# A change to a kernel

A Trainium2 kernel in raw Bass. Each change is traced through the code before it is run; then its result is given, and at the end why.

## The inputs

From the reference program:

~~~python
kernel_name = 'mk_vit_tower_d2_tok_img768_r4_e685b1'
~~~

The reference program's inputs, by name, type and shape:

~~~text
x: float32 [16, 3, 96, 96]
L0_tok_W_proj: float32 [192, 768]
L0_tok_b_proj: float32 [192]
L0_tok_g_in: float32 [768]
L0_tok_g_out: float32 [192]
L0_attn_W_in: float32 [768, 192]
L0_attn_W_conv: float32 [384, 1, 4]
L0_attn_b_conv: float32 [384]
L0_attn_W_dt: float32 [384, 384]
L0_attn_b_dt: float32 [384]
L0_attn_A_log: float32 [384, 16]
L0_attn_D_skip: float32 [384]
L0_attn_W_B: float32 [16, 384]
L0_attn_W_C: float32 [16, 384]
L0_attn_W_out: float32 [192, 384]
L0_ffn_router_w: float32 [192, 8]
L0_ffn_router_b: float32 [8]
L0_ffn_w1: float32 [8, 192, 512]
L0_ffn_w2: float32 [8, 192, 512]
L0_ffn_w3: float32 [8, 512, 192]
L1_attn_w_qkv: float32 [192, 576]
L1_attn_w_proj: float32 [192, 192]
L1_ffn_input_ids: int32 [1, 512]
L1_ffn_gate_w: float32 [192, 8]
L1_ffn_gate_bias: float32 [8]
L1_ffn_w1: float32 [8, 192, 768]
L1_ffn_w2: float32 [8, 768, 192]
L1_ffn_w3: float32 [8, 192, 768]
L1_ffn_w1s: float32 [192, 768]
L1_ffn_w2s: float32 [768, 192]
L1_ffn_w3s: float32 [192, 768]
~~~

## The kernel

This version passes the check below. Parts that the changes do not touch are left out, as marked.

~~~python
from contextlib import ExitStack
import concourse.bass as bass
import numpy as np
from concourse import mybir
ALU = mybir.AluOpType
ACT = mybir.ActivationFunctionType
F32 = mybir.dt.float32
BF16 = mybir.dt.bfloat16
AX_X = mybir.AxisListType.X
ds = bass.ds
B, CH, IMG, PATCH = 16, 3, 96, 16
SIDE = IMG // PATCH
S = SIDE * SIDE
T = B * S
PD = PATCH * PATCH * CH
D = 192
P = 128
TP = 96
NT = T // TP
KP, KC = 96, D // 96
HB = B // 2
TH = HB * S
# ... lines 23 to 27 left out
E = 8
# ... lines 29 to 41 left out
SLOTS = P
CHUNK = 256
ROW = 512
TAGGED = ROW + 4
# ... lines 46 to 52 stand in the diff
TAB = "natural_log_exp_and_others"
class Layer:
    def __init__(self, hid, top, shared):
        self.hid, self.top, self.shared = hid, top, shared
        self.chunks = hid // CHUNK
        self.first = -(-T // SLOTS) if shared else 0
        self.routed = (top * T + E * (SLOTS - 1)) // SLOTS
        self.tiles = self.first + self.routed
        self.experts = E + shared
        self.start = self.first + (3 if shared else 4)
        self.a, self.b, self.d = 2 * hid, hid, hid // P * D
        self.cols = self.a + self.b + self.d
LAYERS = (Layer(512, 1, 0), Layer(768, 2, 1))
def group_tokens(g):
    return min(GT, T - g * GT)
def build(nc, a, out):
    with ExitStack() as ctx:
        def sb(name, shape, dt=F32):
            return ctx.enter_context(nc.sbuf_tensor(name, shape, dt))
        sems = {}
        def sem(name):
            if name not in sems:
                sems[name] = ctx.enter_context(nc.semaphore(name))
            return sems[name]
        class Chain:
            def __init__(self, eng, name):
                self.eng, self.s, self.n = eng, sem(name), 0
            def __call__(self, ins, lag=0):
                self.n += 1
                ins.then_inc(self.s, 1)
                if self.n > lag:
                    self.eng.wait_ge(self.s, self.n - lag)
        ps = ctx.enter_context(nc.psum_tensor("ps", [P, 8, 512], F32))
# ... lines 86 to 94 left out
        L0, L1 = LAYERS
        X0, Y0 = 0, (L1.experts - 1) * L1.cols
        big = sb("big", [P, Y0 + L0.experts * L0.cols])
        wex = (big[:, Y0:], big[:, 0:Y0 + L1.cols])
        wpair = [wex[n].bitcast(BF16).rearrange("p (e c w) -> p e c w", e=LAYERS[n].experts, w=2) for n in range(2)]
        wflat = [wex[n].bitcast(BF16).rearrange("p (e c) -> p e c", e=LAYERS[n].experts) for n in range(2)]
        wf32 = [wex[n].rearrange("p (e c) -> p e c", e=LAYERS[n].experts) for n in range(2)]
        land = sb("land", [P, 2, L1.a // 2])
        o = X0
        def carve(cols, rows=P):
            nonlocal o
            o += cols
            return big[0:rows, o - cols:o]
# ... lines 108 to 144 left out
        at = o
# ... lines 146 to 150 left out
        at = o
# ... lines 152 to 158 left out
        kT = carve(HA * T).rearrange("p (a t) -> p a t", a=HA)
        vaug = carve(NG * NH * 32).rearrange("p (g h d) -> p g h d", g=NG, h=NH)
        zm = carve(2 * HA * P).rearrange("p (r a m) -> p r a m", r=2, a=HA)
        pT = carve(3 * HG * GT).rearrange("p (r f) -> p r f", r=3)
        qbd = carve(2 * HA * HG * GT).rearrange("p (r a j t) -> p r a j t", r=2, a=HA, j=HG)
        assert o <= Y0 + L0.experts * L0.cols
# ... lines 165 to 176 stand in the diff
                self.hf = carve(2 * CHUNK).rearrange("p (r c) -> p r c", r=2)
                self.hb = carve(2 * CHUNK).bitcast(BF16).rearrange("p (r w c) -> p r w c", r=2, w=2)
# ... lines 179 to 187 stand in the diff
        rb = sb("rb", [TP, 2, E])
        cst = sb("cst", [TP, 8 + EXP_MAX + E * E + L1.tiles + 2 * NT])
        first = cst[:, 0:8]
        steps = cst[:, 8:8 + EXP_MAX]
        before = cst[:, 8 + EXP_MAX:8 + EXP_MAX + E * E].rearrange("p (e f) -> p e f", e=E)
        numbers = cst[:, 8 + EXP_MAX + E * E:]
        places = cst[:, 8 + EXP_MAX + E * E + L1.tiles:].rearrange("p (k n) -> p k n", k=2)
        tri = sb("tri", [TP, 2, TP], BF16)
        identb = sb("identb", [P, P], BF16)
# ... lines 197 to 199 left out
        tag_w = sb("tag_w", [P, 2])
        rs = sb("rs", [TP, 4, NT])
        slotf = sb("slotf", [TP, NT])
        te_pairs = sb("te_pairs", [TP, 24])
        slot = sb("slot", [TP, 2, 2, NT], mybir.dt.uint32)
        chosen = sb("chosen", [TP, NT, E], BF16)
# ... lines 206 to 216 stand in the diff
            return ap[:, n * TH:(n + 1) * TH]
        def mo_bank(i):
            if i < NT // 2:
                return ps[0:TP, 4 + i // 2, i % 2 * 256:i % 2 * 256 + D]
            return ps[0:TP, i - NT // 2, 0:D]
# ... lines 222 to 230 stand in the diff
            for n in range(start):
                step(n, n % 2)
            rounds = (lay.tiles - start - 3) // 2
            with eng.Fori(0, rounds) as i:
                for t in range(2):
                    step(2 * i + (start + t), (start + t) % 2)
            for n in range(start + 2 * rounds, lay.tiles):
                step(n, n % 2)
        @block.sync
        def _(sp):
            def load(dst, name, key=None):
                sp.dma_start(dst, a[name]).then_inc(sem("ld_" + (key or name)), 16)
            load(wp, "wp")
            load(gin[:], "gin")
            for n in range(2):
                sp.dma_start(xT[:, :, n * TH:(n + 1) * TH], a["xT"][:, :, n * TH:(n + 1) * TH]).then_inc(
# ... lines 247 to 257 left out
            pieces = 0
            def load_whole(L, e):
# ... lines 260 to 262 left out
                done = sem(f"ld_ex{(L * E + e) % 4}")
                sp.dma_start(dst[:, 0:lay.a], src[:, 0:lay.a]).then_inc(done, 16)
                sp.dma_start(dst[:, lay.a + lay.b:], src[:, 2 * lay.a:]).then_inc(done, 16)
            def load_landing(L, e):
                nonlocal pieces
                lay = LAYERS[L]
                for n in range(2):
                    ge(sp, sem("land_used"), pieces - 1)
                    sp.dma_start(land[:, n, 0:lay.b], a[f"ex{L}"][e][:, lay.a + n * lay.b:lay.a + (n + 1) * lay.b]).then_inc(
# ... lines 272 to 278 stand in the diff
                    load_whole(L, e)
                for e in numbers:
                    load_landing(L, e)
# ... lines 282 to 288 left out
            load(tri[:], "tri", "wr")
            load(identb[:], "identb", "wr")
            load_experts(0, range(E))
            sp.wait_ge(sem("mo_mm"), NT)
            load_experts(1, range(early))
            clear(1)
# ... lines 295 to 308 stand in the diff
                sp.dma_start(out[i * TP:(i + 1) * TP, :], h[:, i, :]).then_inc(sem("stored"), 16)
            sp.wait_ge(sem("stored"), 16 * NT)
        @block.tensor
        def _(pe):
            def mm(o_, l, r, start, stop):
                return nc.tensor.matmul(o_, l, r, start=start, stop=stop)
# ... lines 315 to 433 left out
            def experts(L):
                lay, t = LAYERS[L], tl[L]
                CH = lay.chunks
                split = [(0, 1), (2, 1), (0, 0)]
                def turn_x(n, par):
                    if L == 1 and isinstance(n, int) and n in (lay.first, lay.first + 1):
                        pe.wait_ge(sem("ld_sorted"), 32)
                    else:
                        other = 16 if L == 1 and (not isinstance(n, int) or n > lay.first) else 0
                        pe.wait_ge(sem(f"ld_xt{L}_{par}"), 8 * n + (16 - 8 * par - other))
                    ge(pe, sem(f"xT_done{L}"), n)
# ... lines 445 to 457 left out
                def gate_up(n, par, c, e):
                    q, r = CH * n + c, (CH * par + c) % 2
                    if c == 0:
                        ge(pe, sem(f"xT_done{L}"), n + 1)
                    ge(pe, sem(f"silu_done{L}"), q - 1)
                    ge(pe, sem(f"up_done{L}"), q - 1)
                    o_ = ps[:, r, 0:2 * CHUNK]
# ... lines 465 to 470 left out
                def turn_h(q, r):
                    ge(pe, sem(f"h_split{L}"), q + 1)
                    ge(pe, sem(f"hT_done{L}"), q - 1)
# ... lines 474 to 478 left out
                def down(q, r, n, par, c, e):
                    ge(pe, sem(f"hT_done{L}"), q + 1)
                    if c == 0:
                        ge(pe, sem(f"o_done{L}"), n - 1)
                    at = lay.a + lay.b
# ... lines 484 to 491 left out
                def expert(n):
                    if isinstance(n, int):
                        if n not in known:
                            known[n] = 0 if n < lay.first else pe.value_load(
                                tei[0:1, L, 0, n:n + 1], min_val=0, max_val=lay.experts - 1)
                        return known[n]
                    return None
                def four(n):
                    word = pe.value_load(tei[0:1, L, 1, ds(n - 2, 1)], min_val=0, max_val=lay.experts ** 4 - 1)
                    digits = []
                    for _ in range(3):
                        digits.append(pe.snap(word % lay.experts))
# ... lines 504 to 512 stand in the diff
                    else:
                        if par == lay.start % 2:
                            in_loop[:] = four(n)
                        at = 2 + (par - lay.start) % 2
                        recent = [in_loop[at], in_loop[at - 1], in_loop[at - 2]]
                    e = recent[0]
                    pe.wait_ge(sem("land_used"), 2 * e + 2 * (1 + L * E))
                    for c in range(CH):
                        q = CH * n + c
                        gate_up(n, par, c, e)
                        if c == 0 and not (isinstance(n, int) and n == lay.tiles - 1):
                            turn_x(n + 1, 1 - par)
                        if not isinstance(n, int) or q >= 2:
                            turn_h(q - 2, (CH * par + c) % 2)
                        if not isinstance(n, int) or q >= 3:
                            back = -((c - 3) // CH)
# ... lines 529 to 535 stand in the diff
                        turn_h(q, q % 2)
                    n = q // CH
                    down(q, q % 2, n, n % 2, q % CH, expert(n))
            transposes(xn, 1)
# ... lines 540 to 562 left out
            def scores(g, aa):
                G, n = group_tokens(g), HA * g + aa
                pe.wait_ge(sem("kbd_done"), aa + 1)
                ge(pe, sem("max_done"), n - 1)
# ... lines 567 to 569 left out
            def minus_maxima(g):
                G = group_tokens(g)
                pe.wait_ge(sem("max_done"), HA * (g + 1))
                ge(pe, sem("qbd_done"), g)
# ... lines 574 to 576 left out
            def scores_turned(g, aa):
                G, n = group_tokens(g), HA * g + aa
                pe.wait_ge(sem("qbd_done"), g + 1)
                ge(pe, sem("p_done"), n - 2)
                mm(ps[0:G, 2 + n % 3, 0:HG * GT].rearrange("p (j t) -> p j t", j=HG)[:, :, 0:G],
                   kT[:, aa, g * GT:g * GT + G], qbd[:, g % 2, aa, :, 0:G], True, True).then_inc(sem("st_mm"), 1)
            def weighted(g, aa):
                G, n = group_tokens(g), HA * g + aa
                pe.wait_ge(sem("p_done"), n + 1)
                if aa == 0:
                    ge(pe, sem("yu_done"), g)
# ... lines 588 to 591 left out
            def spread_sums(g):
                G = group_tokens(g)
                pe.wait_ge(sem("yu_done"), g + 1)
                ge(pe, sem("sums_read"), g)
# ... lines 596 to 624 left out
        def _(act):
# ... lines 626 to 674 left out
            for u in range(UNITS):
# ... lines 676 to 689 left out
                if u in c_units:
# ... lines 691 to 693 left out
                    for n in range(k * QUAD, (k + 1) * QUAD):
                        act.wait_ge(sem("c_mm"), n + 1)
                        nc.scalar.activation(Cb[:, n % NS, :], ps[:, 4 + n % 2, 0:TH],
                                             ACT.Copy).then_inc(sem("cb_ready"), 1)
            def experts(L):
# ... lines 699 to 705 stand in the diff
                    if isinstance(n, int) and (n >= lay.tiles or L == 1 and n in (lay.first, lay.first + 1)):
                        return
                    act.dma_start(t.xt[:, par, :].bitcast(F32), tile(x_rows, n)).then_inc(sem(f"ld_xt{L}_{par}"), 16)
                def turned_x(n, par):
                    act.wait_ge(sem(f"tx_mm{L}"), n + 1)
# ... lines 711 to 718 stand in the diff
                    nc.scalar.activation(t.hT[:, r].rearrange("p k m -> p (k m)"),
# ... lines 720 to 726 stand in the diff
                    act.dma_start(xs_d[L][0:T, 0:ROW // 2].rearrange("(n p) c -> p n c", p=TP),
                                  t.row[:, :, 0:ROW].bitcast(F32)).then_inc(sem(f"in_order{L}"), 16)
                    nc.scalar.activation(t.rows[:, 1, :, 0:ROW], t.row[:, :, 0:ROW], ACT.Copy).then_inc(sem("row_twice"), 1)
                    act.wait_ge(sem(f"in_order{L}"), 16)
# ... lines 731 to 738 left out
                def step(n, par):
                    for c in range(CH):
                        q, r = CH * n + c, (CH * par + c) % 2
                        act.wait_ge(sem(f"gu_mm{L}"), q + 1)
                        ge(act, sem(f"h_split{L}"), q - 1)
                        nc.scalar.activation(t.gs[:, r, :], ps[:, r, 0:CHUNK], ACT.Silu).then_inc(sem(f"silu_done{L}"), 1)
                        if c == 0 and not (isinstance(n, int) and n == lay.tiles - 1):
# ... lines 746 to 762 stand in the diff
            experts(0)
            act.preload_act_table_set(TAB)
            act.wait_ge(sem("d_mm0"), L0.tiles)
# ... lines 766 to 784 left out
            def outputs(g):
                G = group_tokens(g)
                act.wait_ge(sem("pv_mm"), HA * (g + 1))
                ge(act, sem("yT_done"), g - 1)
# ... lines 789 to 791 left out
            for g in range(NG):
# ... lines 793 to 795 left out
                for n in range(HA * g, HA * (g + 1)):
                    act.wait_ge(sem("st_mm"), n + 1)
                    ge(act, sem("pv_mm"), n - 2)
# ... lines 799 to 809 left out
            experts(1)
        @block.gpsimd
        def _(pool):
# ... lines 813 to 835 stand in the diff
                lay, t = LAYERS[L], tl[L]
                pool.wait_ge(sem(f"cleared{L}"), 16)
                pool.wait_ge(sem(f"rows{L}"), 1)
                pool.wait_ge(sem(f"slots{L}"), 1)
                for k in range(lay.top):
                    for i in range(NT):
                        PV.indirect_dma_start(out=xs_d[L], out_offset=bass.IndirectOffsetOnAxis(
                            ap=slot[:, L, k, i:i + 1], axis=0), in_=t.rows[:, k, i, :].bitcast(F32),
                            in_offset=None).then_inc(sem(f"sorted{L}"), 16)
                pool.wait_ge(sem(f"sorted{L}"), 16 * lay.top * NT)
                if L == 0:
                    return
# ... lines 848 to 861 stand in the diff
            PV.memset(xpad[:, :, :, 0:CONV - 1], 0.0).then_inc(sem("pads_clear"), 1)
            PV.memset(dA_flat.rearrange("p (b t) -> p b t", t=S)[:, :, 0:1], 0.0).then_inc(sem("rings_clear"), 1)
            for e in range(1, SPLIT_EARLY):
                split(0, e)
            for u in range(UNITS - 1):
# ... lines 867 to 871 left out
                PV.tensor_tensor(w, w, Cb[:, q * QUAD:(q + 1) * QUAD, :], ALU.mult).then_inc(sem("prod_done"), 1)
            for e in range(SPLIT_EARLY, SPLIT_MID):
                split(0, e)
# ... lines 875 to 883 stand in the diff
            PV.memset(zm, 0.0)
# ... lines 885 to 901 stand in the diff
            V = nc.vector
            V.memset(eps_tile[:], EPS).then_inc(sem("consts"), 1)
            dve.wait_ge(sem("ld_wp"), 16)
            dve.wait_ge(sem("ld_gin"), 16)
            for k in range(PK):
                last = V.tensor_scalar(wp[:, k, :], wp[:, k, :], gin[:, k:k + 1], None, ALU.mult)
# ... lines 908 to 910 left out
            for i in range(NT):
                dve.wait_ge(sem("tok_mm"), i + 1)
                V.scalar_tensor_tensor(h[:, i, :], ps[0:TP, i, 0:D], ssq[:, 1, i:i + 1], bproj[:], ALU.mult,
                                       ALU.add).then_inc(sem("tok_y"), 1)
# ... lines 915 to 917 left out
            def norm(L, update):
# ... lines 919 to 929 left out
                for i in range(NT):
                    V.tensor_scalar(xn[:, i, :], h[:, i, :], mv[:, i, 0:1], rstd[:, i:i + 1], ALU.subtract,
                                    ALU.mult).then_inc(sem("ln_xn"), 1)
# ... lines 933 to 935 left out
            def convolve(c):
                dve.wait_ge(sem("in_x"), 2 * c + 2)
                cv = cacc[:, c, :].rearrange("p (b t) -> p b t", b=B)
                for j in range(CONV):
# ... lines 940 to 944 left out
                    else:
                        V.scalar_tensor_tensor(cv, tap, wconv[:, c, j:j + 1], cv, ALU.mult,
                                               ALU.add).then_inc(sem("conv_done"), 1)
            for n in range(2 * DC):
                c, hf = n // 2, n % 2
                dve.wait_ge(sem("in_mm"), n + 1)
                V.tensor_copy(xpad[:, c, hf * HB:(hf + 1) * HB, CONV - 1:],
                              ps[:, 4 + n % 4, 0:TH].rearrange("p (b t) -> p b t", b=HB)).then_inc(sem("in_x"), 1)
# ... lines 953 to 962 left out
            V.tensor_tensor(bcp[64:96], bcr[64:96], bcm[64:96], ALU.subtract).then_inc(sem("bc_split"), 1)
            def low_steps(c):
                dve.wait_ge(sem("dt_mm"), c + 1)
                V.tensor_scalar(two(dtb[:, c, :]), ps[:, 2 + 2 * c:4 + 2 * c, 0:TH], bdt[:, c:c + 1], EXP_SAFE,
                                ALU.add, ALU.min).then_inc(sem("dt_min"), 1)
            def steps_of(c):
                dve.wait_ge(sem("dt_ln"), c + 1)
                V.scalar_tensor_tensor(two(dtb[:, c, :]), ps[:, 2 + 2 * c:4 + 2 * c, 0:TH], bdt[:, c:c + 1],
                                       two(dtb[:, c, :]), ALU.add, ALU.max).then_inc(sem("dt_ready"), 1)
# ... lines 972 to 976 left out
            def scan(u):
# ... lines 978 to 980 left out
                V.tensor_tensor_scan(w, dA[:, u % DECAY].rearrange("p q t -> p (q t)"), w, 0.0, ALU.mult,
                                     ALU.add).then_inc(sem("scan_done"), 1)
            def skip_and_gate(g):
                hf, c = g // DC, g % DC
                dve.wait_ge(sem("y_mm"), NQ * (g + 1))
                V.scalar_tensor_tensor(half(yz[:, c, :], hf), half(xc[:, c, :], hf), dskip[:, c:c + 1],
                                       ps[:, 6 + g % 2, 0:TH], ALU.mult, ALU.add).then_inc(sem("y_evac"), 1)
                dve.wait_ge(sem("y_evac"), g + 1)
                V.tensor_tensor(half(yz[:, c, :], hf), half(yz[:, c, :], hf), half(zs[:, c, :], hf),
                                ALU.mult).then_inc(sem("yz_ready"), 1)
            for u in range(UNITS + 1):
                if u < UNITS:
# ... lines 993 to 995 left out
                    for v in (2 * u, 2 * u + 1):
                        dve.wait_ge(sem("b_mm"), v + 1)
                        x2 = half(dtx[:, c, :], hf).unsqueeze(1).to_broadcast([P, 2, TH])
                        V.tensor_tensor(work[:, u % WORK, 2 * (v % 2):2 * (v % 2) + 2],
                                        ps[:, 2 * (v % 2):2 * (v % 2) + 2, 0:TH], x2,
                                        ALU.mult).then_inc(sem("dbx_done"), 1)
# ... lines 1002 to 1013 left out
            V.tensor_tensor(w, w, Cb[:, NS - QUAD:NS, :], ALU.mult).then_inc(sem("last_prod"), 1)
# ... lines 1015 to 1018 left out
            def rows(L):
                r, half_row = tl[L].row, ROW // 2
                dve.wait_ge(sem("ln_xn"), NT * (2 * L + 2))
                link(V.tensor_copy(r[:, :, 0:D], xn[:]))
                link(V.tensor_tensor(r[:, :, half_row:half_row + D], xn[:], r[:, :, 0:D], ALU.subtract))
                V.tensor_copy(r[:, :, D:half_row], r[:, :, P:D])
                V.tensor_copy(r[:, :, half_row + D:ROW], r[:, :, half_row + P:half_row + D]).then_inc(sem(f"rows{L}"), 1)
# ... lines 1026 to 1053 stand in the diff
                        up_ps = ps[:, r, CHUNK:2 * CHUNK]
                        dve.wait_ge(sem(f"silu_done{L}"), q + 1)
                        if L == 1:
                            V.tensor_scalar(t.up[:, r, :], up_ps, LIMIT, -LIMIT, ALU.min,
                                            ALU.max).then_inc(sem(f"up_done{L}"), 1)
                            dve.wait_ge(sem(f"up_done{L}"), q + 1)
                        if L == 1:
                            V.scalar_tensor_tensor(t.hf[:, r, :], t.gs[:, r, :], SILU_LIMIT, t.up[:, r, :], ALU.min,
                                                   ALU.mult).then_inc(sem(f"h_made{L}"), 1)
                            dve.wait_ge(sem(f"h_made{L}"), q + 1)
                        else:
                            V.tensor_tensor(t.hf[:, r, :], up_ps, t.gs[:, r, :], ALU.mult).then_inc(sem(f"up_done{L}"), 1)
                            dve.wait_ge(sem(f"up_done{L}"), q + 1)
                        ge(dve, sem(f"th_mm{L}"), q - 1)
                        V.tensor_copy(t.hb[:, r, 0, :], t.hf[:, r, :]).then_inc(sem(f"h_high{L}"), 1)
# ... lines 1069 to 1075 stand in the diff
                                read_tags(n + 1, 1 - par)
                        back = -((c - 3) // CH)
                        if (c - 3) % CH == CH - 1 and not (isinstance(n, int) and n < back):
# ... lines 1079 to 1087 stand in the diff
                return ap.unsqueeze(2).to_broadcast([TP, NT, E])
            def bcast_e(ap):
                return ap.unsqueeze(1).to_broadcast([TP, NT, E])
            def pick(dst, value, top, tmp, best):
                link(V.tensor_tensor(tmp, value, top, ALU.is_ge))
# ... lines 1093 to 1098 left out
            def choose(L, picks):
                if len(picks) == 1:
                    V.tensor_copy(chosen[:], picks[0]).then_inc(sem(f"chosen{L}"), 1)
                else:
                    V.tensor_tensor(chosen[:], picks[0], picks[1], ALU.add).then_inc(sem(f"chosen{L}"), 1)
            def slots(L, picks):
# ... lines 1105 to 1120 left out
                last.then_inc(sem(f"slots{L}"), 1)
# ... lines 1122 to 1129 left out
                V.scalar_tensor_tensor(tei[:, L, 1, lay.first:lay.tiles - 3], te_pairs[:, 2:J - 1], float(lay.experts ** 2),
                                       te_pairs[:, 0:J - 3], ALU.mult, ALU.add).then_inc(sem(f"te_ready{L}"), 1)
# ... lines 1132 to 1135 left out
            link(V.tensor_tensor(rt[:, 2], logits, bcast_e(rb[:, 0, :]), ALU.add))
            link(V.tensor_reduce(rs[:, 0], rt[:, 2], AX_X, ALU.max))
            V.tensor_tensor(rt[:, 0], rt[:, 2], bcast(rs[:, 0]), ALU.subtract).then_inc(sem("route_x0"), 1)
            dve.wait_ge(sem("route_exp0"), 1)
            link(V.tensor_reduce(rs[:, 2], rt[:, 1], AX_X, ALU.max))
# ... lines 1141 to 1154 stand in the diff
                m, hf = n // 2, n % 2
                dve.wait_ge(sem("qk_mm"), n + 1)
                if m < HA:
                    V.tensor_tensor(half(kT[:, m, :], hf), ps[:, 4 + n % 4, 0:TH], half(kmask, hf),
                                    ALU.add).then_inc(sem("qk_done"), 1)
                else:
                    V.scalar_tensor_tensor(half(qT[:, m - HA, :], hf), ps[:, 4 + n % 4, 0:TH], DH ** -0.5,
                                           half(qmask, hf), ALU.mult, ALU.add).then_inc(sem("qk_done"), 1)
            dve.wait_ge(sem("attn_consts"), 1)
            dve.wait_ge(sem("qk_done"), 4 * HA)
            def maxima(g, aa):
                G, n = group_tokens(g), HA * g + aa
                dve.wait_ge(sem("s_mm"), n + 1)
                ge(dve, sem("zm_mm"), g - 1)
# ... lines 1169 to 1171 left out
            def queries(g):
                G = group_tokens(g)
                dve.wait_ge(sem("zm_mm"), g + 1)
                ge(dve, sem("st_mm"), HA * (g - 1))
# ... lines 1176 to 1180 left out
            def divide(g):
                G = group_tokens(g)
                dve.wait_ge(sem("sums_mm"), g + 1)
                ge(dve, sem("yT_done"), g)
# ... lines 1185 to 1187 left out
                V.tensor_tensor(yT[:, :, g * GT:g * GT + G], yu[:, g % 2, :, 0:G], rden[:, :, 0:G],
                                ALU.mult).then_inc(sem("yT_done"), 1)
# ... lines 1190 to 1209 left out
            V.tensor_tensor(rt[:, 7], rt[:, 7], rt[:, 8], ALU.add).then_inc(sem("route_u1"), 1)
# ... lines 1211 to 1224 left out
            def behind(n):
                if n == L1.tiles - 3:
                    dve.wait_ge(sem("ld_shared"), 16)
# ... lines 1228 to 1243 left out
            for n in range(2):
                dve.wait_ge(sem(f"back1_{n}"), 32)
                part = slice(n * (NT // 2), (n + 1) * (NT // 2))
# ... lines 1247 to 1251 left out
def kernel(**inputs):
# ... lines 1253 to 1258 left out
    def rows(w, p):
# ... lines 1260 to 1285 left out
    def experts(gate, up, down):
        n, hid = gate.shape[0], gate.shape[2]
        gu = _np.stack([gate.reshape(n, D, -1, CHUNK), up.reshape(n, D, -1, CHUNK)], 3).reshape(n, D, 2 * hid)
        dn = down.reshape(n, hid // P, P, D).transpose(0, 2, 1, 3).reshape(n, P, -1)
        return _np.concatenate([gu[:, 0:P], _np.concatenate([gu[:, P:], gu[:, P:]], 1), dn], 2)
    steps = SLOTS * _np.arange(EXP_MAX)
    before = (_np.arange(E)[None, :] < _np.arange(E)[:, None]).reshape(-1)
# ... lines 1293 to 1301 stand in the diff
        "xT": rows(patches.T, P), "xtok": rows(patches, TP),
        "bproj": every(f["L0_tok_b_proj"]), "gout": every(f["L0_tok_g_out"]),
        "ident": _np.eye(P, dtype=_np.float32),
        "win": rows(f["L0_attn_W_in"].T, KP),
        "wconv": f["L0_attn_W_conv"].reshape(DC, P, CONV).transpose(1, 0, 2), "bconv": col(f["L0_attn_b_conv"]),
        "wdt": rows(f["L0_attn_W_dt"].T, P), "bdt": col(f["L0_attn_b_dt"]),
        "alog": f["L0_attn_A_log"].reshape(DC, P, NS).transpose(1, 0, 2), "dskip": col(f["L0_attn_D_skip"]),
        "wbc": rows(_np.concatenate([wbc, wbc, wbc], 0).T, P), "sel": sel,
# ... lines 1310 to 1316 stand in the diff
        "ex1": experts(both("L1_ffn_w1s", "L1_ffn_w1"), both("L1_ffn_w3s", "L1_ffn_w3"), both("L1_ffn_w2s", "L1_ffn_w2")),
    }
    nc = _bacc.Bacc("TRN2", target_bir_lowering=False, num_devices=1)
    arrays = {f"in_{k}": _np.ascontiguousarray(v) for k, v in arrays.items()}
    args = {k[3:]: nc.dram_tensor(k, v.shape, _mybir.dt.from_np(v.dtype), kind="ExternalInput").ap()
# ... lines 1322 to 1326 left out
~~~

## The check

Each version is built for the chip and then run in the instruction-level simulator with its race detector on. The run must end, and the outputs must be finite and agree with the reference within bounds. A version can fail by a data race, a semaphore race, a deadlock, NaN or inf, wrong values, a read of memory that it has not written, or a refusal by the build. The simulator fills memory that was never written with NaN and refuses most reads of bytes that still belong to an earlier tile.

## Change 1, to the kernel above

~~~diff
--- before.py
+++ after.py
@@ -46,7 +46,7 @@
 EXP_MAX = T // SLOTS + 1
 SPLIT_EARLY = 6
 SPLIT_MID = 7
-SPLIT_FIRST = 3
+SPLIT_FIRST = 2
 RANK_AT = 64
 NQ = NS // QUAD
 UNITS = DC * 2 * NQ
@@ -165,12 +165,12 @@
         kbd_at = Y0 - HA * HG * T
         kbd = big[:, kbd_at:Y0].rearrange("p (a j t) -> p a j t", a=HA, j=HG)
         class Tiles:
-            def __init__(self, at, top, width):
+            def __init__(self, at, top):
                 nonlocal o
                 o = at
-                self.rows = carve(top * NT * width // 2, TP).bitcast(BF16).rearrange("p (k n c) -> p k n c", k=top, n=NT)
+                self.rows = carve(top * NT * TAGGED // 2, TP).bitcast(BF16).rearrange("p (k n c) -> p k n c", k=top, n=NT)
                 self.row = self.rows[:, 0]
-                self.xt = carve(2 * width // 2).bitcast(BF16).rearrange("p (r c) -> p r c", r=2)
+                self.xt = carve(TAGGED).bitcast(BF16).rearrange("p (r c) -> p r c", r=2)
                 self.xT = carve(2 * ROW // 2).bitcast(BF16).rearrange("p (r k m) -> p r k m", r=2, k=4)
                 self.gs = carve(2 * CHUNK).rearrange("p (r c) -> p r c", r=2)
                 self.up = carve(2 * CHUNK).rearrange("p (r c) -> p r c", r=2)
@@ -179,9 +179,9 @@
                 self.hT = carve(2 * CHUNK).bitcast(BF16).rearrange("p (r k m) -> p r k m", r=2, k=4)
                 self.ot = carve(2 * D).rearrange("p (r d) -> p r d", r=2)
                 self.back = [big[0:TP, at + NT * D * k:at + NT * D * (k + 1)].rearrange("p (n d) -> p n d", n=NT)
-                             for k in range(2)]
-        tiles_cols = NT * ROW // 2 + 2 * ROW + 10 * CHUNK + 2 * D
-        tl = (Tiles(Y0 - tiles_cols, 1, ROW), Tiles(Y0 + L1.cols, 2, TAGGED))
+                             for k in range(top)]
+        tiles_cols = NT * TAGGED // 2 + TAGGED + ROW + 10 * CHUNK + 2 * D
+        tl = (Tiles(Y0 - tiles_cols, 1), Tiles(Y0 + L1.cols, 2))
         shared = carve(NT * D, TP).rearrange("p (n d) -> p n d", n=NT)
         early = min(Y0 - tiles_cols, kbd_at) // L1.cols
         wr = sb("wr", [KP, 2, KC, E])
@@ -206,11 +206,12 @@
         te = sb("te", [TP, E, 24])
         tef = sb("tef", [TP, 24])
         tei = sb("tei", [TP, 2, 2, 24], mybir.dt.int32)
-        mp = sb("mp", [TP, NT])
+        rounded = tl[0].up.bitcast(BF16)[:, :, 0:D]
         block = ctx.enter_context(nc.Block())
-        xs_d = [nc.dram_tensor(f"sorted{n}", (LAYERS[n].tiles * SLOTS, (ROW, TAGGED)[n] // 2), F32, kind="Internal").ap() for n in range(2)]
-        od_d = [nc.dram_tensor(f"made{n}", (LAYERS[n].tiles * SLOTS, D), F32, kind="Internal").ap() for n in range(2)]
-        by_token = nc.dram_tensor("by_token", (2 * T + L1.routed * SLOTS, D), F32, kind="Internal").ap()
+        xs_d = [nc.dram_tensor(f"sorted{n}", (LAYERS[n].tiles * SLOTS, TAGGED // 2), F32, kind="Internal").ap() for n in range(2)]
+        made_d = nc.dram_tensor("made", (L1.first * SLOTS, D), F32, kind="Internal").ap()
+        by_token = [nc.dram_tensor(f"by_token{n}", (LAYERS[n].top * T + LAYERS[n].routed * SLOTS, D), F32,
+                                   kind="Internal").ap() for n in range(2)]
         per_half = DC * NQ
         c_units = list(range(NQ)) + list(range(per_half - 1, per_half - 1 + NQ))
         def half(ap, n):
@@ -222,9 +223,6 @@
         def ge(eng, s, value):
             if not isinstance(value, int) or value > 0:
                 eng.wait_ge(s, value)
-        def all_stored(eng, L):
-            for par in range(2):
-                eng.wait_ge(sem(f"od{L}_{par}"), 16 * ((LAYERS[L].tiles + 1 - par) // 2))
         def sweep(eng, L, step):
             lay = LAYERS[L]
             start = lay.start
@@ -272,7 +270,7 @@
                         sem(f"ld_land{n}"), 16)
                     pieces += 1
             def clear(L):
-                sp.dma_start(xs_d[L], a["blank"][0:LAYERS[L].tiles * SLOTS, 0:(ROW, TAGGED)[L] // 2]).then_inc(
+                sp.dma_start(xs_d[L], a[f"blank{L}"]).then_inc(
                     sem(f"cleared{L}"), 16)
             def load_experts(L, numbers):
                 for e in numbers[0:2]:
@@ -295,14 +293,14 @@
             sp.wait_ge(sem("s_mm"), NG * HA)
             load_experts(1, range(early, L1.experts))
             for k in range(2):
-                sp.wait_ge(sem(f"od1_{k}"), 16 * ((L1.first + 1 - k) // 2))
-            sp.dma_start(shared, od_d[1][0:T].rearrange("(n p) c -> p n c", p=TP)).then_inc(sem("ld_shared"), 16)
+                sp.wait_ge(sem(f"od_{k}"), 16 * ((L1.first + 1 - k) // 2))
+            sp.dma_start(shared, made_d[0:T].rearrange("(n p) c -> p n c", p=TP)).then_inc(sem("ld_shared"), 16)
             for par in range(2):
-                sp.wait_ge(sem(f"placed{par}"), 16 * (L1.routed // 2))
+                sp.wait_ge(sem(f"placed1_{par}"), 16 * (L1.routed // 2))
             for n in range(2):
                 for k in range(2):
                     m = n * (NT // 2)
-                    sp.dma_start(tl[1].back[k][:, m:m + NT // 2, :], by_token[k * T + n * TH:k * T + (n + 1) * TH].rearrange(
+                    sp.dma_start(tl[1].back[k][:, m:m + NT // 2, :], by_token[1][k * T + n * TH:k * T + (n + 1) * TH].rearrange(
                         "(n p) c -> p n c", p=TP)).then_inc(sem(f"back1_{n}"), 16)
             for i in range(NT):
                 sp.wait_ge(sem("h_final"), i + 1)
@@ -504,9 +502,13 @@
                         word = pe.snap(word // lay.experts)
                     return digits + [word]
                 in_loop = []
+                if L == 0:
+                    pe.wait_ge(sem("te_ready0"), 1)
+                    for n in range(lay.tiles):
+                        expert(n)
                 turn_x(0, 0)
                 def step(n, par):
-                    if isinstance(n, int) and n == lay.first:
+                    if isinstance(n, int) and n == lay.first and L == 1:
                         pe.wait_ge(sem(f"te_ready{L}"), 1)
                     if isinstance(n, int):
                         recent = [expert(n - b) if n >= b else 0 for b in range(3)]
@@ -529,7 +531,11 @@
                             down(q - 3, (CH * par + c + 1) % 2, n - back, (par + back) % 2, (c - 3) % CH, recent[back])
                     if L == 1 and isinstance(n, int) and n == 0:
                         rank(1)
-                sweep(pe, L, step)
+                if L == 0:
+                    for n in range(lay.tiles):
+                        step(n, n % 2)
+                else:
+                    sweep(pe, L, step)
                 Q = CH * lay.tiles
                 for q in range(Q - 3, Q):
                     if q >= Q - 2:
@@ -699,7 +705,7 @@
                 lay, t = LAYERS[L], tl[L]
                 CH = lay.chunks
                 x_rows = xs_d[L].rearrange("(n p) c -> n p c", p=P)
-                o_rows = od_d[L].rearrange("(n p) c -> n p c", p=P)
+                o_rows = made_d.rearrange("(n p) c -> n p c", p=P)
                 def tile(rows, n):
                     return rows[n] if isinstance(n, int) else rows[ds(n, 1)].rearrange("o p c -> p (o c)")
                 def load_x(n, par):
@@ -711,8 +717,8 @@
                     nc.scalar.activation(t.xT[:, par].rearrange("p k m -> p (k m)"),
                                          ps[:, 6, 0:ROW // 2].bitcast(BF16), ACT.Copy).then_inc(sem(f"xT_done{L}"), 1)
                 def load_next(n, par):
-                    if L == 1 and not (isinstance(n, int) and n < lay.first):
-                        act.wait_ge(sem("tag_read"), n - (lay.first - 1))
+                    if not (isinstance(n, int) and n < lay.first):
+                        act.wait_ge(sem(f"tag_read{L}"), n - (lay.first - 1))
                     load_x(n + 2, par)
                 def turned_h(q, r):
                     act.wait_ge(sem(f"th_mm{L}"), q + 1)
@@ -720,7 +726,7 @@
                                          ps[:, 2 + r, 0:CHUNK].bitcast(BF16), ACT.Copy).then_inc(sem(f"hT_done{L}"), 1)
                 def store(n, par):
                     act.wait_ge(sem(f"o_done{L}"), n + 1)
-                    act.dma_start(tile(o_rows, n), t.ot[:, par, :]).then_inc(sem(f"od{L}_{par}"), 16)
+                    act.dma_start(tile(o_rows, n), t.ot[:, par, :]).then_inc(sem(f"od_{par}"), 16)
                 if lay.first:
                     act.wait_ge(sem(f"cleared{L}"), 16)
                     act.wait_ge(sem(f"rows{L}"), 1)
@@ -746,17 +752,20 @@
                             turned_x(n + 1, 1 - par)
                         if not isinstance(n, int) or q >= 2:
                             turned_h(q - 2, r)
-                        if c == L and not (isinstance(n, int) and n == lay.tiles - 1):
+                        if c == 1 and not (isinstance(n, int) and n == lay.tiles - 1):
                             load_next(n + 1, 1 - par)
-                        if c == CH - 1 and (n >= 2 if isinstance(n, int) else True) and (
-                                L == 0 or isinstance(n, int) and n < lay.first + 2):
+                        if c == CH - 1 and isinstance(n, int) and 2 <= n < lay.first + 2 and lay.first:
                             store(n - 2, par)
                 sweep(act, L, step)
                 for q in range(CH * lay.tiles - 2, CH * lay.tiles):
                     turned_h(q, q % 2)
                 if L == 0:
-                    for n in range(lay.tiles - 2, lay.tiles):
-                        store(n, n % 2)
+                    for par in range(2):
+                        act.wait_ge(sem(f"placed0_{par}"), 16 * (lay.tiles // 2))
+                    for n in range(2):
+                        act.dma_start(t.back[0][:, n * (NT // 2):(n + 1) * (NT // 2), :],
+                                      by_token[0][n * TH:(n + 1) * TH].rearrange("(n p) c -> p n c", p=TP)).then_inc(
+                            sem(f"back0_{n}"), 16)
             norm(1)
             act.wait_ge(sem("route_x0"), 1)
             nc.scalar.activation(rt[:, 1], rt[:, 0], ACT.Exp).then_inc(sem("route_exp0"), 1)
@@ -813,23 +822,24 @@
             PV = nc.gpsimd
             link = Chain(pool, "pool_chain")
             pieces = 0
-            def split(L, e):
+            def split(L, e, parts=range(4)):
                 nonlocal pieces
-                lay = LAYERS[L]
-                n = L * E + e
-                pool.wait_ge(sem(f"ld_ex{n % 4}"), 32 * (n // 4 + 1))
-                for lo, hi in ((0, lay.a), (lay.a + lay.b, lay.cols)):
-                    last = PV.tensor_tensor(wpair[L][:, e, lo:hi, 0], wf32[L][:, e, lo:hi], wpair[L][:, e, lo:hi, 1],
-                                            ALU.subtract)
-                link(last)
-                for n in range(2):
-                    pool.wait_ge(sem(f"ld_land{n}"), 16 * (pieces // 2 + 1))
-                    f = land[:, n, 0:lay.b]
+                lay, n = LAYERS[L], L * E + e
+                for part in parts:
+                    if part < 2:
+                        pool.wait_ge(sem(f"ld_ex{n % 4}"), 32 * (n // 4 + 1))
+                        lo, hi = ((0, lay.a), (lay.a + lay.b, lay.cols))[part]
+                        link(PV.tensor_tensor(wpair[L][:, e, lo:hi, 0], wf32[L][:, e, lo:hi], wpair[L][:, e, lo:hi, 1],
+                                              ALU.subtract))
+                        continue
+                    half_of = part - 2
+                    pool.wait_ge(sem(f"ld_land{half_of}"), 16 * (pieces // 2 + 1))
+                    f = land[:, half_of, 0:lay.b]
                     high = f.bitcast(BF16).rearrange("p (c w) -> p c w", w=2)[:, :, 1]
-                    at = 2 * lay.a + n * lay.b
+                    at = 2 * lay.a + half_of * lay.b
                     link(PV.tensor_scalar(wflat[L][0:64, e, at:at + lay.b], high[0:64], 1.0, 0.0, ALU.mult, ALU.add))
-                    last = PV.tensor_tensor(wflat[L][64:128, e, at:at + lay.b], f[64:128], high[64:128], ALU.subtract)
-                    last.then_inc(sem("land_used"), 1)
+                    PV.tensor_tensor(wflat[L][64:128, e, at:at + lay.b], f[64:128], high[64:128],
+                                     ALU.subtract).then_inc(sem("land_used"), 1)
                     pieces += 1
                     pool.wait_ge(sem("land_used"), pieces)
             def sort(L):
@@ -848,14 +858,11 @@
                 for n in range(lay.first, lay.first + 2):
                     ge(pool, sem(f"tx_mm{L}"), n - 1)
                     pool.dma_start(t.xt[:, n % 2, :].bitcast(F32), xs_d[L][n * P:(n + 1) * P]).then_inc(sem("ld_sorted"), 16)
-            def bring_back(L):
-                lay, t = LAYERS[L], tl[L]
-                all_stored(pool, L)
-                for i in range(NT):
-                    for k in range(lay.top):
-                        PV.indirect_dma_start(out=t.back[k][:, i, :], out_offset=None, in_=od_d[L],
-                                              in_offset=bass.IndirectOffsetOnAxis(ap=slot[:, L, k, i:i + 1], axis=0)
-                                              ).then_inc(sem(f"back{L}"), 16)
+            def place(L, n, par):
+                pool.wait_ge(sem(f"o_done{L}"), n + 1)
+                PV.indirect_dma_start(out=by_token[L], out_offset=bass.IndirectOffsetOnAxis(
+                    ap=tag_to[:, par:par + 1], axis=0), in_=tl[L].ot[:, par, :],
+                    in_offset=None).then_inc(sem(f"placed{L}_{par}"), 16)
             split(0, 0)
             pool.wait_ge(sem("tok_mm"), NT)
             pool.wait_ge(sem("r_in"), 1)
@@ -875,9 +882,13 @@
             sort(0)
             for e in range(SPLIT_MID, E):
                 split(0, e)
-            for e in range(SPLIT_FIRST):
-                split(1, e)
-            bring_back(0)
+            for n in range(L0.tiles):
+                place(0, n, n % 2)
+                if n < 4 * SPLIT_FIRST:
+                    pool.wait_ge(sem(f"placed0_{n % 2}"), 16 * (n // 2 + 1))
+                    split(1, n // 4, (n % 4,))
+            for par in range(2):
+                pool.wait_ge(sem(f"placed0_{par}"), 16 * (L0.tiles // 2))
             pool.wait_ge(sem("d_mm0"), L0.tiles)
             PV.memset(vaug[:, :, :, DH:DH + 1], 1.0)
             PV.memset(vaug[:, :, :, DH + 1:], 0.0)
@@ -885,17 +896,12 @@
             PV.memset(qbd, 0.0)
             pool.wait_ge(sem("h_new"), 3 * NT)
             PV.memset(kbd, 0.0).then_inc(sem("attn_consts"), 1)
-            pool.wait_ge(sem("back0"), 16 * NT)
             for e in range(SPLIT_FIRST, L1.experts):
                 split(1, e)
             pool.wait_ge(sem("row_twice"), 1)
             sort(1)
-            def place(n, par):
-                pool.wait_ge(sem("o_done1"), n + 1)
-                PV.indirect_dma_start(out=by_token, out_offset=bass.IndirectOffsetOnAxis(ap=tag_to[:, par:par + 1], axis=0),
-                                      in_=tl[1].ot[:, par, :], in_offset=None).then_inc(sem(f"placed{par}"), 16)
             for n in range(L1.first, L1.tiles):
-                place(n, n % 2)
+                place(1, n, n % 2)
         @block.vector
         def _(dve):
             link = Chain(dve, "dve_chain")
@@ -1026,28 +1032,38 @@
             def experts(L, between_tiles=None):
                 lay, t = LAYERS[L], tl[L]
                 CH = lay.chunks
+                def wait_placed(n, par):
+                    dve.wait_ge(sem(f"placed{L}_{par}"), 8 * n - (8 * lay.first + 8 * ((lay.first + par) % 2)))
                 def made(n, par):
+                    shared_tile = isinstance(n, int) and n < lay.first
                     dve.wait_ge(sem(f"d_mm{L}"), n + 1)
-                    if L == 0 or isinstance(n, int) and n < lay.first + 2:
-                        ge(dve, sem(f"od{L}_{par}"), 8 * n - 8 * par)
+                    if lay.first:
+                        if isinstance(n, int) and n < lay.first + 2:
+                            ge(dve, sem(f"od_{par}"), 8 * n - 8 * par)
+                        else:
+                            dve.wait_ge(sem(f"od_{par}"), 16 * ((lay.first + 1 - par) // 2))
+                    if not (isinstance(n, int) and n < lay.first + 2):
+                        wait_placed(n, par)
+                    o_, out_ps = t.ot[:, par, :], ps[:, 4 + par, 0:D]
+                    if shared_tile:
+                        last = V.tensor_copy(o_, out_ps)
+                    elif L == 1:
+                        last = V.tensor_scalar(o_, out_ps, tag_w[:, par:par + 1], None, ALU.mult)
                     else:
-                        dve.wait_ge(sem(f"od{L}_{par}"), 16 * ((lay.first + 1 - par) // 2))
-                        dve.wait_ge(sem(f"placed{par}"), 8 * n - (8 * lay.first + 8 * ((lay.first + par) % 2)))
-                    if L == 0 or isinstance(n, int) and n < lay.first:
-                        V.tensor_copy(t.ot[:, par, :], ps[:, 4 + par, 0:D]).then_inc(sem(f"o_done{L}"), 1)
-                    else:
-                        V.tensor_scalar(t.ot[:, par, :], ps[:, 4 + par, 0:D], tag_w[:, par:par + 1], None,
-                                        ALU.mult).then_inc(sem(f"o_done{L}"), 1)
+                        V.tensor_copy(rounded[:, par, :], out_ps).then_inc(sem("o_rounded"), 1)
+                        dve.wait_ge(sem("o_rounded"), n + 1)
+                        last = V.tensor_scalar(o_, rounded[:, par, :], tag_w[:, par:par + 1], None, ALU.mult)
+                    last.then_inc(sem(f"o_done{L}"), 1)
                 def read_tags(n, par):
                     dve.wait_ge(sem(f"tx_mm{L}"), n + 1)
-                    V.tensor_copy(tags[:, par, :], t.xt[:, par, ROW:TAGGED].bitcast(F32)).then_inc(sem("tag_read"), 1)
+                    V.tensor_copy(tags[:, par, :], t.xt[:, par, ROW:TAGGED].bitcast(F32)).then_inc(sem(f"tag_read{L}"), 1)
                 def use_tags(n, par):
-                    dve.wait_ge(sem("tag_read"), n - (lay.first - 1))
+                    dve.wait_ge(sem(f"tag_read{L}"), n - (lay.first - 1))
                     if not (isinstance(n, int) and n < lay.first + 2):
-                        dve.wait_ge(sem(f"placed{par}"), 8 * n - (8 * lay.first + 8 * ((lay.first + par) % 2)))
+                        wait_placed(n, par)
                     V.tensor_copy(tag_w[:, par:par + 1], tags[:, par, 1:2])
-                    V.tensor_copy(tag_to[:, par:par + 1], tags[:, par, 0:1]).then_inc(sem("tag_moved"), 1)
-                    dve.wait_ge(sem("tag_moved"), n - (lay.first - 1))
+                    V.tensor_copy(tag_to[:, par:par + 1], tags[:, par, 0:1]).then_inc(sem(f"tag_moved{L}"), 1)
+                    dve.wait_ge(sem(f"tag_moved{L}"), n - (lay.first - 1))
                 def step(n, par):
                     for c in range(CH):
                         q, r = CH * n + c, (CH * par + c) % 2
@@ -1069,7 +1085,7 @@
                         dve.wait_ge(sem(f"h_high{L}"), q + 1)
                         V.tensor_tensor(t.hb[:, r, 1, :], t.hf[:, r, :], t.hb[:, r, 0, :],
                                         ALU.subtract).then_inc(sem(f"h_split{L}"), 1)
-                        if L == 1 and c == 0:
+                        if c == 0:
                             if not (isinstance(n, int) and n <= lay.first):
                                 use_tags(n - 1, 1 - par)
                             if not isinstance(n, int) or lay.first <= n + 1 < lay.tiles:
@@ -1079,9 +1095,10 @@
                             made(n - back, (par + back) % 2)
                     if between_tiles and isinstance(n, int):
                         between_tiles(n)
+                if lay.first == 0:
+                    read_tags(0, 0)
                 sweep(dve, L, step)
-                if L == 1:
-                    use_tags(lay.tiles - 1, (lay.tiles - 1) % 2)
+                use_tags(lay.tiles - 1, (lay.tiles - 1) % 2)
                 for n in range((CH * lay.tiles - 3) // CH, lay.tiles):
                     made(n, n % 2)
             def bcast(ap):
@@ -1141,14 +1158,14 @@
             pick(rt[:, 4], rt[:, 1], bcast(rs[:, 2]), rt[:, 3], rs[:, 3])
             choose(0, [rt[:, 4]])
             link(V.tensor_reduce(rs[:, 1], rt[:, 1], AX_X, ALU.add))
-            link(V.reciprocal(mp[:], rs[:, 1]))
+            tag = tl[0].rows[:, 0, :, ROW:TAGGED].bitcast(F32)
+            V.tensor_copy(tag[:, :, 0], places[:, 0])
+            link(V.reciprocal(tag[:, :, 1], rs[:, 1]))
             slots(0, [rt[:, 4]])
             experts(0)
-            accb = tl[0].back[1].bitcast(BF16)[:, :, 0:D]
-            dve.wait_ge(sem("back0"), 16 * NT)
-            link(V.tensor_copy(accb, tl[0].back[0]))
             def add_experts(i):
-                return V.scalar_tensor_tensor(h[:, i, :], accb[:, i, :], mp[:, i:i + 1], h[:, i, :], ALU.mult, ALU.add)
+                dve.wait_ge(sem(f"back0_{i // (NT // 2)}"), 16)
+                return V.tensor_tensor(h[:, i, :], tl[0].back[0][:, i, :], h[:, i, :], ALU.add)
             norm(2, add_experts)
             dve.wait_ge(sem("ld_attn"), 96)
             for n in range(4 * HA):
@@ -1293,9 +1310,9 @@
     cst = _np.concatenate([_np.arange(E, 0, -1), steps, before, _np.arange(LAYERS[1].tiles)])
     places = _np.arange(2 * T).reshape(2, NT, TP).transpose(2, 0, 1).reshape(TP, -1)
     cst = _np.concatenate([every(cst), places], 1).astype(_np.float32)
-    slots = LAYERS[1].tiles * SLOTS
-    blank = _np.zeros((slots, TAGGED // 2), _np.float32)
-    blank[LAYERS[1].first * SLOTS:, ROW // 2] = 2 * T + _np.arange(LAYERS[1].routed * SLOTS)
+    blank = [_np.zeros((lay.tiles * SLOTS, TAGGED // 2), _np.float32) for lay in LAYERS]
+    for b, lay in zip(blank, LAYERS):
+        b[lay.first * SLOTS:, ROW // 2] = lay.top * T + _np.arange(lay.routed * SLOTS)
     tri = _np.stack([_np.triu(_np.ones((TP, TP)), 1), _np.ones((TP, TP))], 1).astype(_ml.bfloat16)
     arrays = {
         "wp": rows(f["L0_tok_W_proj"].T, P), "gin": col(f["L0_tok_g_in"]),
@@ -1310,7 +1327,7 @@
         "wout": rows(f["L0_attn_W_out"].T, P),
         "wr": _np.stack([rows(f["L0_ffn_router_w"], KP), rows(f["L1_ffn_gate_w"], KP)], 1),
         "rb": every(_np.stack([f["L0_ffn_router_b"], f["L1_ffn_gate_bias"]], 0)),
-        "cst": cst, "blank": blank, "tri": tri, "identb": _np.eye(P, dtype=_ml.bfloat16),
+        "cst": cst, "blank0": blank[0], "blank1": blank[1], "tri": tri, "identb": _np.eye(P, dtype=_ml.bfloat16),
         "wqk": rows(wqk.reshape(D, -1), KP), "wv": rows(wqkv[:, 2 * D:], KP), "wpr": rows(wpr.reshape(-1, D), P),
         "sums": sums.reshape(P, P), "qmask": qmask, "kmask": kmask,
         "ex0": experts(f["L0_ffn_w1"], f["L0_ffn_w2"], f["L0_ffn_w3"]),
~~~

### Trace

1. Hunks in order.
- `SPLIT_FIRST` 3→2: experts of layer 1 split early.
- `Tiles`: both layers use `TAGGED` rows; `back` has `top` entries; `tiles_cols` grows; `early` depends on it.
- `mp` goes; `rounded` aliases `tl[0].up`; DRAM `made_d`, `by_token[n]`.
- `all_stored` goes; `clear` reads `blank{L}`.
- SP: renamed `od_k`, `placed1_par`.
- PE: layer 0 loads all experts after `te_ready0`, before `turn_x(0, 0)`, and is unrolled.
- ACT: `load_next` waits `tag_read{L}`, at `c == 1`; layer 0 stores go; `back0_n` loads are added.
- Pool: `split` by parts; `bring_back` becomes `place(0, …)` interleaved with `split(1, …)`; the `back0` wait goes.
- DVE: `made`, `read_tags`, `use_tags` for both layers; tags written into `tl[0].rows`; `add_experts`.
- Host: two blanks.

2. Numbers. T=576, NT=6. L0: CH=2, first=0, routed=(576+1016)//128=12 tiles, start=4, cols=1024+512+768=2304. L1: first=5, routed=16, cols=1536+768+1152=3456, Y0=27648. `tiles_cols`=1548+516+512+2560+384=5520, which equals the carves (rows 1548, xt 516, xT 512, five of 512, ot 384), so `tl[0]` ends at Y0. `early`: 22128//3456=6; before 22144//3456=6. `kbd_at` is unchanged, so `early` keeps its value. `back[0]` is 1152 columns, inside `rows`.

3. Are the layer 0 tags written before the sort reads them? `tensor_copy(tag[:, :, 0], places[:, 0])` and `link(V.reciprocal(tag[:, :, 1], …))` precede `slots(0, …)`, which increments `slots0`; `sort` waits on `slots{L}`. The fp32 view starts at byte 1024 of a 1032-byte row, 4-byte aligned. The 16 extra columns reach into `wex[1]` expert 6 space, loaded only after `s_mm` = NG·HA. `blank0` gives empty slots the targets 576..2111, and `by_token[0]` has 576+1536=2112 rows. Each token has one slot, so scatter indices are unique and rows 0..575 are all written.

4. Does `tag_read0` deadlock ACT? `step(0)`, c=1: `load_next(1, 1)` waits `tag_read0 >= 1-(0-1)` = 2, i.e. `read_tags(1)`, issued in DVE `step(0)` c=0 after `tx_mm0 >= 2`. PE issues `turn_x(1)` in `step(0)` c=0, needing `xT_done0 >= 1` and the load of tile 1, both earlier. Last: `load_next(11)` waits for 12; reads are tile 0 plus tiles 1..11 = 12. The reload of `xt[par]` thus follows both the transpose and the tag read. The prologue (lines 731 to 738) is left out; `load_next(0, 0)` there would wait for 1, met by the new `read_tags(0, 0)`. In the loop, n runs 4..7 (rounds=(12-4-3)//2=2), then 8..11 static.

5. `tags` and `tag_w` order on DVE. At `step(n)` c=0: `use_tags(n-1, 1-par)` reads `tags[1-par]`, waits `tag_moved0 >= n`, then `read_tags(n+1, 1-par)` overwrites it. `made`: c=0 gives (0-3)%2=1=CH-1, back=2; c=1 gives 0, no call. So `made(n-2, par)` follows `use_tags(n-1, 1-par)` at c=0 and reads `tag_w[par]`, set in step n-1 for tile n-2. The next write of `tag_w[par]` is `use_tags(n)` in step n+1, behind `wait_placed(n, par)`: n=2 gives 16, n=3 gives 24-8=16, n=11 gives 80. That is place(n-2) complete, itself behind `o_done0`. Tail: `use_tags(11, 1)` needs place(9), behind `made(9)` in step 11; then `made(10)`, `made(11)` from range(21//2=10, 12). All twelve are made once.

6. Do `placed0_par` waits have one meaning? Place(n) waits `o_done0 >= n+1`; `made(n)` for n≥2 waits for place(n-2) to complete, so one DMA per semaphore is in flight. Totals are 6·16=96 each, matching `16 * (lay.tiles // 2)` on ACT and Pool. `od_par` is now layer 1 only: stores at n=2..6 cover tiles 0..4, 48 on par 0 and 32 on par 1, the SP values. `made_d` has 640 rows for five tiles.

7. `rounded`. `up` is used only under `L == 1`, and that is `tl[1].up`, so `tl[0].up` is free. The copy from PSUM writes it and `o_rounded >= n+1` orders the read. Its next write at `made(n+2)` follows `wait_placed`, behind `o_done0`. In layer 1 neither branch reaches it.

8. Across layers, `tags`, `tag_w`, `tag_to` are shared. DVE reaches layer 1 after `add_experts` waits on `back0_0` and `back0_1`, DMAs that ACT issues after both `placed0` reach 96. The same waits order the DRAM scatter before the gather; `back[0]` overwrites `rows` long after the sort read them (`sorted0`, then tile loads). i//3 gives 0,0,0,1,1,1, matching the halves of TH=288 rows.

9. Removed waits. `pool.wait_ge(back0)` goes: `kbd` may overlap `tl[0]`, but its memset waits `h_new >= 3*NT`, which by its count follows `norm(2, add_experts)`; the incrementing lines are left out. `all_stored` guarded the reads of `ot`; Pool now waits `placed0` = 96 before that memset. The `vaug`, `zm`, `qbd` memsets keep `d_mm0 >= 12`.

10. Does the interleaved split stall the places? n=0..7 gives experts 0,1, parts 0..3. Parts 2,3 wait `ld_land` at 16·(pieces//2+1), pieces 16,17 → 144. SP issues those after `mo_mm` = NT and `land_used >= pieces-1` = 15, 16, from layer 0 splits finished before the loop. `ld_ex0 >= 32·3` for n=8 comes from `load_whole(1, 0)` at the same point. None depends on a place. PE layer 0 needs `land_used <= 16`. Experts 2..8 follow, so all nine are split in order. Each part is now linked or waited.

11. PE. `te_ready0` now precedes `turn_x(0, 0)`; it comes from `slots(0)`, which needs no `turn_x`, so no cycle. Twelve `value_load` results are now live together on one engine, each read from step n to n+2. Is there register room? The Trainium skill does not say how many registers a sequencer has. The passing code loaded ten static values in layer 0 (four before the loop and six after it), the four digits of `four` with their snaps and the loop counter, and seven static values in layer 1. The removal of the layer 0 loop frees its registers. The question cannot be settled from the printed lines.

12. Layer 1 conditions: `c == 1` equals the former `c == L`; the store condition reduces to the former one; `made` keeps both waits for n≥7 (7 → 56-40=16 on par 1... for par 1 the offset is 40+0, for par 0 it is 48, n=8 → 16).

13. Weighing. No traced count or order fails. Values: `rounded × 1/sum` added to `h` equals the earlier `accb × mp + h`. The riskiest new access is the rewrite of `tag_to[par]` under an indirect DMA, closed by `wait_placed(n, par)` in `use_tags`. The open risks are register room on PE (a build refusal) and the omitted prologue. The forecast is a pass.

Verdict before the run: it passes the check (chance of passing: 66 in 100).

### Result

The version passed the check.

## Why change 1 passed

A near version failed with a data race:

~~~text
RaceCondition: Single-core race (core 0)
WRITE(rounded) without proper synchronization with prior op READ(rounded) which is DVE instruction #338, but this WRITE is only synchronized with DVE instructions through #337.
Prior Instruction I-7110 : DVE TensorScalarPtr wait:S[o_rounded]>=11 out=[dt.float32@big_set+27264:[[46080, 128], [1, 192]]] in=[dt.bfloat16@rounded_set:[[192, 128], [1, 192]], dt.float32@tag_w_set:[[2, 128], [1, 1]]] op0=AluOpType.mult reverse0=False op1=AluOpType.bypass reverse1=False apply_transpose=False is_tensor_scalar_addr=False is_scalar_tensor_tensor=False is_tensor_tensor_scan=False negate_second_output=False  update:S[o_done0]++1
[cut]
~~~

From that version to this one:

~~~diff
--- before.py
+++ after.py
@@ -207,5 +207,5 @@
         tef = sb("tef", [TP, 24])
         tei = sb("tei", [TP, 2, 2, 24], mybir.dt.int32)
-        rounded = sb("rounded", [P, D], BF16)
+        rounded = tl[0].up.bitcast(BF16)[:, :, 0:D]
         block = ctx.enter_context(nc.Block())
         xs_d = [nc.dram_tensor(f"sorted{n}", (LAYERS[n].tiles * SLOTS, TAGGED // 2), F32, kind="Internal").ap() for n in range(2)]
@@ -1051,7 +1051,7 @@
                         last = V.tensor_scalar(o_, out_ps, tag_w[:, par:par + 1], None, ALU.mult)
                     else:
-                        V.tensor_copy(rounded[:], out_ps).then_inc(sem("o_rounded"), 1)
+                        V.tensor_copy(rounded[:, par, :], out_ps).then_inc(sem("o_rounded"), 1)
                         dve.wait_ge(sem("o_rounded"), n + 1)
-                        last = V.tensor_scalar(o_, rounded[:], tag_w[:, par:par + 1], None, ALU.mult)
+                        last = V.tensor_scalar(o_, rounded[:, par, :], tag_w[:, par:par + 1], None, ALU.mult)
                     last.then_inc(sem(f"o_done{L}"), 1)
                 def read_tags(n, par):
~~~

The most exposed new access is the rewrite of `rounded` in `made` for layer 0. A `tensor_copy` fills it and a later `tensor_scalar` reads it. `o_rounded >= n + 1` orders that read after its write, but not the next write after that read. The next write needs a wait that covers the read, or an explicit drain, between the two.

In the near version `rounded` was one buffer. The message names the read by `TensorScalarPtr wait:S[o_rounded]>=11`, which is `made(10)`. The write is cut from the message, but the only later write of `rounded` is the copy in `made(11)`. The tail loop `range((CH * lay.tiles - 3) // CH, lay.tiles)` issues 10 and 11 back to back. `wait_placed(11, 1)` asks for 88 - 8 = 80, which is place(9), so it covers `o_done0 >= 10` only and not the read of tile 10. Inside the sweep, other DVE instructions with waits stand between successive `made` calls.

This version indexes `rounded[:, par, :]`. The previous reader of that half is `made(n - 2)`. `wait_placed(n, par)` waits for place(n - 2), which waited on `o_done{L} >= n - 1`. For n = 11, that is the read in `made(9)`.

The message shows the rule for DVE: a write needs a wait that covers the prior DVE read of the same bytes, or an explicit drain, even though both are on the same engine. Whether the single buffer corrupts data on a chip is not run.

The trace in hindsight. Step 7 decided it: the write at `made(n+2)` follows `wait_placed`, behind `o_done0`, which is the access the near version broke. Step 13 ranked `tag_to[par]` as the riskiest access rather than `rounded`. Step 11 miscounts the static expert values of layer 1: the printed `expert`, `recent` and `sweep` load tiles 5 to 7 before the loop and tiles 16 to 20 after it, eight and not seven. Step 10's claim that none of the loads depends on a place holds for expert 0 only: the landing loads of expert 1 wait for `land_used` 17 and 18, which Pool raises at n = 2 and 3 behind `placed0` waits. Those are earlier places, so no cycle forms. Neither slip touches the result.

The pass settles the PE register doubt of step 11 and the deadlock doubt of step 4. These steps rested on left-out lines:
- Step 2: `kbd_at`, with `HA` and `HG` not printed.
- Step 3: the inside of `slots`.
- Step 4: the ACT prologue.
- Step 9: the `h_new` increments.
- Step 10: the parts of the load order that are not printed.
- Step 11: the register room on PE, which no printed line gives.

To carry over. When a change adds a scratch buffer that one engine writes and then reads in each trip, find the wait that orders the next write after the last read. Check it in the tail loop, where trips run back to back and a wait built for trip n - 2 covers only a buffer split by parity.
